# A change to a kernel

A Trainium2 kernel in Tile for eight cores. Each change is traced through the code before it is run; then its result is given, and at the end why.

## The inputs

From the reference program:

~~~python
kernel_name = 'mk_adj_preln_d2_adj_512_f85b59'
def setup_float32(seed: int = 0):
    np.random.seed(seed)
    _w = jnp.asarray
    def _rec_inputs():
        import jax
        import jax.numpy as jnp
        _gk = jax.random.key(0)
        x = -0.0003929 + 0.9999 * jax.random.normal(jax.random.fold_in(_gk, 1), (128, 128, 512), jnp.float32)
        _w = (1.0 + jnp.arange(128, dtype=jnp.float32)) ** -0.5
        _w = _w / _w.mean()
        _pij = jnp.clip(0.0625 * _w[:, None] * _w[None, :], 0.0, 1.0)
        _a = jax.random.uniform(jax.random.fold_in(_gk, 2), (128, 128)) < _pij
        _a = jnp.logical_or(_a, jnp.swapaxes(_a, -1, -2))
        _a = jnp.logical_or(_a, jnp.eye(128, dtype=bool))
        _af = _a.astype(jnp.float32)
        _af = _af * jax.random.uniform(jax.random.fold_in(_gk, 3), (128, 128), jnp.float32, 0.05, 1)
        adj = _af
        return x, adj
    x, adj = _rec_inputs()
    def _L0_gnn_setup():
        import jax, jax.numpy as jnp
        import numpy as np
        B, N, F_IN, F_OUT = (16, 2048, 512, 512)
        key = jax.random.key(0)
        k1, k2, k3 = jax.random.split(key, 3)
        x = jax.random.normal(k1, (B, N, F_IN), dtype=jnp.float32)
        adj = jax.random.uniform(k2, (N, N), dtype=jnp.float32)
        bound = np.sqrt(6.0 / F_OUT)
        weight = jax.random.uniform(k3, (F_IN, F_OUT), dtype=jnp.float32, minval=-bound, maxval=bound)
        bias = jnp.zeros((F_OUT,), dtype=jnp.float32)
        return {'x': x, 'adj': adj, 'weight': weight, 'bias': bias}
    _L0_gnn_all = _L0_gnn_setup()
    _L0_gnn_in = {k: v for k, v in _L0_gnn_all.items() if k in ('weight', 'bias', )}
    del _L0_gnn_all
    def _L1_gnn_setup():
        import jax, jax.numpy as jnp
        import numpy as np
        B, N, D, H = (4, 2048, 512, 8)
        HD = D // H
        key = jax.random.key(0)
        ks = jax.random.split(key, 10)
        x = jax.random.normal(ks[0], (B, N, D), dtype=jnp.float32)
        adj = (jax.random.uniform(ks[1], (N, N)) < 0.1).astype(jnp.float32)
        s = 1.0 / np.sqrt(D)
        Wq = jax.random.normal(ks[2], (D, D), dtype=jnp.float32) * s
        Wk = jax.random.normal(ks[3], (D, D), dtype=jnp.float32) * s
        Wv = jax.random.normal(ks[4], (D, D), dtype=jnp.float32) * s
        Wo = jax.random.normal(ks[5], (D, D), dtype=jnp.float32) * s
        bq = jnp.zeros((D,), jnp.float32)
        bk = jnp.zeros((D,), jnp.float32)
        bv = jnp.zeros((D,), jnp.float32)
        bo = jnp.zeros((D,), jnp.float32)
        return {'x': x, 'adj': adj, 'Wq': Wq, 'bq': bq, 'Wk': Wk, 'bk': bk, 'Wv': Wv, 'bv': bv, 'Wo': Wo, 'bo': bo}
    _L1_gnn_all = _L1_gnn_setup()
    _L1_gnn_in = {k: v for k, v in _L1_gnn_all.items() if k in ('Wq', 'bq', 'Wk', 'bk', 'Wv', 'bv', 'Wo', 'bo', )}
    del _L1_gnn_all
    return {
        "x": x,
        "adj": adj,
        "L0_gnn_weight": _L0_gnn_in["weight"],
        "L0_gnn_bias": _L0_gnn_in["bias"],
        "L1_gnn_Wq": _L1_gnn_in["Wq"],
        "L1_gnn_bq": _L1_gnn_in["bq"],
        "L1_gnn_Wk": _L1_gnn_in["Wk"],
        "L1_gnn_bk": _L1_gnn_in["bk"],
        "L1_gnn_Wv": _L1_gnn_in["Wv"],
        "L1_gnn_bv": _L1_gnn_in["bv"],
        "L1_gnn_Wo": _L1_gnn_in["Wo"],
        "L1_gnn_bo": _L1_gnn_in["bo"],
    }
def setup_inputs():
    return {k: jnp.asarray(v).astype(jnp.bfloat16) for k, v in setup_float32(0).items()}
~~~

## The kernel

This version passes the check below.

~~~python
from concourse import bass, mybir
from concourse.libnrt import (
    PhysicalAddress,
    get_dma_mask_from_physical,
    logical_to_physical_core_id,
)
from concourse.masks import make_identity
F32 = mybir.dt.float32
BF16 = mybir.dt.bfloat16
ALU = mybir.AluOpType
ACTF = mybir.ActivationFunctionType
POOL = mybir.EngineType.Pool
NC = 8
B, N, D, H, HD = 128, 128, 512, 8, 64
NB = B // NC
G = 4
C = D // 128
EPS = 1e-5
def input_shard_spec():
    return {"x": (("core_a", "core_b", "hbm"), None, None)}
def kernel(tc, ins, outs):
    nc = tc.nc
    out = outs[0]
    pid = nc.sync.partition_id()
    is0 = pid == 0
    def w_view(name):
        return ins[name][:, :].rearrange("(c p) o -> p c o", p=128)
    with (
        tc.sbuf_pool(name="const", bufs=1) as const,
        tc.sbuf_pool(name="recvp", bufs=1) as recvp,
        tc.sbuf_pool(name="xp", bufs=5) as xp,
        tc.sbuf_pool(name="work", bufs=2) as work,
        tc.sbuf_pool(name="grp", bufs=2) as grp,
        tc.sbuf_pool(name="small", bufs=8) as small,
        tc.psum_pool(name="psum", bufs=1) as psum,
    ):
        ND = 8
        recv = [
            nc.dram_tensor(f"recv{b}", [NC - 1, 128, D], BF16).ap()
            if b < ND
            else recvp.tile([128, NC - 1, D], BF16, name=f"recv{b}")[:]
            for b in range(NB)
        ]
        adj = const.tile([128, 128], BF16, name="adj")
        nc.sync.dma_start(out=adj[:], in_=ins["adj"][:, :])
        xt = []
        def load_x(b):
            t = xp.tile([128, D], BF16, name="x")
            nc.sync.dma_start(out=t[:], in_=ins["x"][b, :, :])
            return t
        xs = {b: load_x(b) for b in range(2)}
        wt = {}
        def load_w(key, name, eng):
            wt[key] = const.tile([128, C, D], BF16, name=key)
            eng.dma_start(out=wt[key][:], in_=w_view(name))
        load_w("w0", "L0_gnn_weight", nc.scalar)
        b0row = const.tile([1, D], BF16, name="b0row")
        borow = const.tile([1, D], BF16, name="borow")
        nc.scalar.dma_start(out=b0row[:], in_=ins["L0_gnn_bias"][None, :])
        nc.scalar.dma_start(out=borow[:], in_=ins["L1_gnn_bo"][None, :])
        colb = const.tile([128, 3, C], BF16, name="colb")
        with nc.allow_non_contiguous_dma(reason="three 512-element bias columns"):
            for j, nm in enumerate(("L1_gnn_bq", "L1_gnn_bk", "L1_gnn_bv")):
                nc.scalar.dma_start(
                    out=colb[:, j, :], in_=ins[nm].rearrange("(c p) -> p c", p=128)
                )
        load_w("wq", "L1_gnn_Wq", nc.sync)
        load_w("wk", "L1_gnn_Wk", nc.sync)
        load_w("wv", "L1_gnn_Wv", nc.sync)
        load_w("wo", "L1_gnn_Wo", nc.sync)
        identf = const.tile([128, 128], F32, name="identf")
        make_identity(nc, identf[:])
        ident = const.tile([128, 128], BF16, name="ident")
        nc.vector.tensor_copy(ident[:], identf[:])
        ones1 = const.tile([1, 128], BF16, name="ones1")
        nc.vector.memset(ones1[:], 1.0)
        mhalf = const.tile([128, 4], F32, name="mhalf")
        nc.vector.memset(mhalf[:], -0.5)
        colf = const.tile([128, 3, C], F32, name="colf")
        nc.vector.tensor_copy(colf[:], colb[:])
        deg = const.tile([128, 1], F32, name="deg")
        nc.vector.reduce_sum(deg[:], adj[:], axis=mybir.AxisListType.X)
        degc = const.tile([128, 1], F32, name="degc")
        nc.vector.tensor_scalar_max(degc[:], deg[:], 1e-37)
        gt = const.tile([128, 1], F32, name="gt")
        nc.vector.tensor_scalar(gt[:], deg[:], 0.0, None, ALU.is_gt)
        dis0 = const.tile([128, 1], F32, name="dis0")
        nc.gpsimd.tensor_tensor(dis0[:], degc[:], mhalf[:, 0:1], ALU.pow)
        dis = const.tile([128, 1], F32, name="dis")
        nc.vector.tensor_mul(dis[:], dis0[:], gt[:])
        an = const.tile([128, 128], F32, name="an")
        nc.vector.tensor_scalar(an[:], adj[:], dis[:], None, ALU.mult)
        atp = psum.tile([128, 128], F32, name="atp", tag="mm", bufs=3)
        nc.tensor.transpose(atp[:], an[:], identf[:])
        at = const.tile([128, 128], F32, name="at")
        nc.vector.tensor_scalar(at[:], atp[:], dis[:], None, ALU.mult)
        bias8 = const.tile([128, 128], F32, name="bias8")
        om = const.tile([128, 128], F32, name="om")
        nc.vector.tensor_scalar(om[:], adj[:], -1.0, 1.0, ALU.mult, ALU.add)
        nc.vector.tensor_scalar(bias8[:], om[:], -1.0e9, 8.0, ALU.mult, ALU.mult)
        b0p = psum.tile([128, D], F32, name="b0p", tag="mm", bufs=3)
        nc.tensor.matmul(b0p[:], lhsT=ones1[:], rhs=b0row[:], start=True, stop=True)
        b0bc = const.tile([128, D], F32, name="b0bc")
        nc.scalar.copy(b0bc[:], b0p[:])
        cbc = const.tile([128, D], F32, name="cbc")
        def make_cbc():
            bvb = const.tile([128, C, 128], BF16, name="bvb")
            nc.vector.tensor_copy(
                bvb[:], colb[:, 2, :].unsqueeze(2).to_broadcast((128, C, 128))
            )
            cp = psum.tile([128, D], F32, name="cp", tag="mm", bufs=3)
            for c in range(C):
                nc.tensor.matmul(
                    cp[:], lhsT=bvb[:, c, :], rhs=wt["wo"][:, c, :], start=c == 0, stop=False
                )
            nc.tensor.matmul(cp[:], lhsT=ones1[:], rhs=borow[:], start=False, stop=True)
            nc.scalar.copy(cbc[:], cp[:])
        NV = 8
        vts = [const.tile([128, H, HD + 1], BF16, name=f"v{i}") for i in range(NV)]
        for v in vts:
            nc.gpsimd.memset(v[:, :, HD : HD + 1], 1.0)
        x1cs = {}
        def stats(src):
            st = small.tile([128, 6], F32, name="st")
            nc.vector.bn_stats(st[:], src)
            mv = small.tile([128, 2], F32, name="mv")
            nc.vector.bn_aggr(mv[:], st[:])
            ve = small.tile([128, 1], F32, name="ve")
            nc.gpsimd.tensor_scalar_add(ve[:], mv[:, 1:2], EPS)
            rs = small.tile([128, 1], F32, name="rs")
            nc.gpsimd.tensor_tensor(rs[:], ve[:], mhalf[:, 0:1], ALU.pow)
            return mv, rs
        def gnn(b, h2T, bb):
            x = xs.pop(b)
            mv, rs = stats(x[:])
            ar = work.tile([128, 128], BF16, name="ar")
            nc.gpsimd.tensor_scalar(ar[:], at[:], rs[:], 1.0, ALU.mult, ALU.mult)
            h1 = work.tile([128, D], BF16, name="h1")
            nc.vector.tensor_scalar(h1[:], x[:], mv[:, 0:1], 0.0, ALU.subtract, ALU.max)
            ahp = psum.tile([128, C, 128], F32, name="ahp", tag="mm", bufs=3)
            for c in range(C):
                nc.tensor.matmul(
                    ahp[:, c, :], lhsT=h1[:, c * 128 : (c + 1) * 128], rhs=ar[:],
                    start=True, stop=True,
                )
            ahT = work.tile([128, C, 128], BF16, name="ahT")
            nc.scalar.copy(ahT[:], ahp[:])
            xb = work.tile([128, D], F32, name="xb")
            nc.gpsimd.tensor_tensor(xb[:], x[:], b0bc[:], ALU.add)
            x1p = psum.tile([128, D], F32, name="x1p", tag="mm", bufs=3)
            for c in range(C):
                nc.tensor.matmul(
                    x1p[:], lhsT=ahT[:, c, :], rhs=wt["w0"][:, c, :],
                    start=c == 0, stop=c == C - 1,
                )
            x1 = work.tile([128, D], F32, name="x1")
            nc.vector.tensor_add(x1[:], x1p[:], xb[:])
            mv2, rs2 = stats(x1[:])
            x1c = grp.tile([128, D], F32, name="x1c", bufs=9)
            nc.gpsimd.tensor_tensor(x1c[:], x1[:], cbc[:], ALU.add)
            x1cs[b] = x1c
            h2 = work.tile([128, D], BF16, name="h2")
            nc.vector.tensor_scalar(
                h2[:], x1[:], mv2[:, 0:1], rs2[:], ALU.subtract, ALU.mult
            )
            htp = psum.tile([128, C, 128], BF16, name="htp", tag="tr", bufs=2)
            for c in range(C):
                nc.tensor.transpose(
                    htp[:, c, :], h2[:, c * 128 : (c + 1) * 128], ident[:]
                )
            nc.scalar.activation(
                h2T[:, :, bb * 128 : (bb + 1) * 128], htp[:], ACTF.Relu
            )
        def qk(key, j, h2T, dst, oc):
            p = psum.tile([128, G * 128], F32, name="qkp", tag="mm", bufs=3)
            for c in range(C):
                nc.tensor.matmul(
                    p[:], lhsT=wt[key][:, c, oc * 128 : (oc + 1) * 128], rhs=h2T[:, c, :],
                    start=c == 0, stop=c == C - 1,
                )
            nc.scalar.activation(
                dst[:, oc, :], p[:], ACTF.Identity, bias=colf[:, j, oc : oc + 1]
            )
        def vproj(b, h2T, bb):
            vt = vts[b % NV]
            p = psum.tile([128, H, HD], F32, name="vp", tag="mm", bufs=3)
            for c in range(C):
                nc.tensor.matmul(
                    p[:].rearrange("p h d -> p (h d)"),
                    lhsT=h2T[:, c, bb * 128 : (bb + 1) * 128], rhs=wt["wv"][:, c, :],
                    start=c == 0, stop=c == C - 1,
                )
            nc.scalar.copy(vt[:, :, 0:HD], p[:])
        def attn(b, qT, kT, bb, cc):
            tok = slice(bb * 128, (bb + 1) * 128)
            nm = small.tile([128, H], F32, name="nm")
            pr = work.tile([128, H, 128], BF16, name="pr")
            sp = [
                psum.tile([128, C, 128], F32, name=f"sp{par}", tag="s", bufs=2)
                for par in range(2)
            ]
            for oc in range(C):
                for par in range(2):
                    half = slice(par * 64, par * 64 + 64)
                    nc.tensor.matmul(
                        sp[par][:, oc, :], lhsT=qT[half, oc, tok], rhs=kT[half, oc, tok],
                        start=True, stop=True,
                    )
            for par in range(2):
                for oc in range(C):
                    h = 2 * oc + par
                    nc.vector.tensor_tensor_reduce(
                        out=sp[par][:, oc, :], in0=sp[par][:, oc, :], in1=bias8[:],
                        scale=-0.125, scalar=3.0e38, op0=ALU.add, op1=ALU.min,
                        accum_out=nm[:, h : h + 1],
                    )
                    nc.scalar.activation(
                        pr[:, h, :], sp[par][:, oc, :], ACTF.Exp,
                        bias=nm[:, h : h + 1], scale=-1.0,
                    )
            ptp = psum.tile([128, H, 128], BF16, name="ptp", tag="tr", bufs=2)
            for h in range(H):
                nc.tensor.transpose(ptp[:, h, :], pr[:, h, :], ident[:])
            pT = work.tile([128, H, 128], BF16, name="pT")
            nc.scalar.copy(pT[:], ptp[:])
            vt = vts[b % NV]
            on = work.tile([128, H, HD], BF16, name="on")
            for q in range(2):
                op = psum.tile([128, 4, HD + 1], F32, name="op", tag="o", bufs=1)
                for j in range(4):
                    h = 4 * q + j
                    nc.tensor.matmul(
                        op[:, j, :], lhsT=pT[:, h, :], rhs=vt[:, h, :], start=True, stop=True
                    )
                rec = small.tile([128, 4, 1], F32, name="rec")
                nc.vector.reciprocal(rec[:], op[:, :, HD : HD + 1])
                nc.vector.tensor_mul(
                    on[:, 4 * q : 4 * q + 4, :], op[:, :, 0:HD],
                    rec[:].to_broadcast((128, 4, HD)),
                )
            otp = psum.tile([128, C, 128], BF16, name="otp", tag="tr", bufs=2)
            onf = on[:].rearrange("p h d -> p (h d)")
            for c in range(C):
                nc.tensor.transpose(otp[:, c, :], onf[:, c * 128 : (c + 1) * 128], ident[:])
            oT = work.tile([128, C, 128], BF16, name="oT")
            nc.scalar.copy(oT[:], otp[:])
            yp = psum.tile([128, D], F32, name="yp", tag="mm", bufs=3)
            for c in range(C):
                nc.tensor.matmul(
                    yp[:], lhsT=oT[:, c, :], rhs=wt["wo"][:, c, :],
                    start=c == 0, stop=c == C - 1,
                )
            y = work.tile([128, D], BF16, name="y", bufs=4)
            nc.vector.tensor_add(y[:], yp[:], x1cs.pop(b)[:])
            nc.sync.dma_start(out=out[b, :, :], in_=y[:], cond=is0)
            ship(b, y, cc)
        def ship(b, y, cc):
            for arm in tc.SwitchCoreId([POOL], n=128):
                rank = arm.logical % NC
                root_phys = logical_to_physical_core_id(arm.logical - rank, arm.node_id_4)
                root = PhysicalAddress.from_phys(root_phys, arm.node_id_4)
                if rank == 0:
                    if b == 0:
                        cc.wait_entry_barrier(synchronizes=[])
                    total = 0
                    for r in range(1, NC):
                        src = logical_to_physical_core_id(arm.logical + r, arm.node_id_4)
                        total += bin(get_dma_mask_from_physical(src, root_phys)).count("1")
                    cc.wait_inc(cc.sems[b], total, acquire=[recv[b]])
                else:
                    cc.remote_dma(
                        recv[b][rank - 1, :, :] if b < ND else recv[b][:, rank - 1, :],
                        y[:], remote_sem=cc.sems[b],
                        pid=root.pnc, routing_id=root.rid,
                        dma_engine_mask=get_dma_mask_from_physical(arm.pa.phys, root_phys),
                    )
            pat = "(r b) n d -> b r n d" if b < ND else "(r b) n d -> b n r d"
            ov = out[:, :, :].rearrange(pat, r=NC)[b]
            nc.sync.dma_start(
                out=ov[1:NC, :, :] if b < ND else ov[:, 1:NC, :], in_=recv[b], cond=is0
            )
        with tc.collective(
            replica_groups=[list(range(NC))],
            shared_outs=recv, sems=NB,
        ) as cc:
            prev = None
            for g in range(NB // G + 1):
                cur = None
                if g < NB // G:
                    h2T = grp.tile([128, C, G * 128], BF16, name="h2T")
                    qT = grp.tile([128, C, G * 128], BF16, name="qT")
                    kT = grp.tile([128, C, G * 128], BF16, name="kT")
                    cur = (g, h2T, qT, kT)
                for i in range(G):
                    if cur:
                        b = g * G + i
                        if b + 2 < NB:
                            xs[b + 2] = load_x(b + 2)
                        if b == 0:
                            make_cbc()
                        gnn(b, h2T, i)
                    if prev:
                        attn(prev[0] * G + i, prev[2], prev[3], i, cc)
                if cur:
                    for oc in range(C):
                        qk("wq", 0, h2T, qT, oc)
                        qk("wk", 1, h2T, kT, oc)
                    for i in range(G):
                        vproj(g * G + i, h2T, i)
                prev = cur
~~~

## The check

Each version is built for the chip and then run in the instruction-level simulator with its race detector on. The run must end, and the outputs must be finite and agree with the reference within bounds. A version can fail by a data race, a semaphore race, a deadlock, NaN or inf, wrong values, a read of memory that it has not written, or a refusal by the build. The simulator fills memory that was never written with NaN and refuses most reads of bytes that still belong to an earlier tile. Tile gives a tile its slot at its first write; tiles of one tag take their slots in the order in which the code first writes them, while other ready work may be reordered; a deadlock over slots is found when the kernel is built.

## Change 1, to the kernel above

~~~diff
--- before.py
+++ after.py
@@ -10,10 +10,13 @@
 ALU = mybir.AluOpType
 ACTF = mybir.ActivationFunctionType
 POOL = mybir.EngineType.Pool
+ENGINES = {
+    mybir.EngineType.PE, mybir.EngineType.DVE, mybir.EngineType.Activation, POOL,
+}
+GROUPS = (2, 4, 4, 4, 2)
 NC = 8
 B, N, D, H, HD = 128, 128, 512, 8, 64
 NB = B // NC
-G = 4
 C = D // 128
 EPS = 1e-5
 def input_shard_spec():
@@ -28,13 +31,13 @@
     with (
         tc.sbuf_pool(name="const", bufs=1) as const,
         tc.sbuf_pool(name="recvp", bufs=1) as recvp,
-        tc.sbuf_pool(name="xp", bufs=5) as xp,
+        tc.sbuf_pool(name="xp", bufs=1) as xp,
         tc.sbuf_pool(name="work", bufs=2) as work,
         tc.sbuf_pool(name="grp", bufs=2) as grp,
         tc.sbuf_pool(name="small", bufs=8) as small,
         tc.psum_pool(name="psum", bufs=1) as psum,
     ):
-        ND = 8
+        ND = 10
         recv = [
             nc.dram_tensor(f"recv{b}", [NC - 1, 128, D], BF16).ap()
             if b < ND
@@ -43,20 +46,28 @@
         ]
         adj = const.tile([128, 128], BF16, name="adj")
         nc.sync.dma_start(out=adj[:], in_=ins["adj"][:, :])
-        xt = []
-        def load_x(b):
-            t = xp.tile([128, D], BF16, name="x")
-            nc.sync.dma_start(out=t[:], in_=ins["x"][b, :, :])
-            return t
-        xs = {b: load_x(b) for b in range(2)}
+        xs = {}
+        def load_x(b, n):
+            t = xp.tile([128, n, D], BF16, name=f"x{b}")
+            nc.sync.dma_start(
+                out=t[:], in_=ins["x"][b : b + n, :, :].rearrange("b n d -> n b d")
+            )
+            for k in range(n):
+                xs[b + k] = t[:, k, :]
         wt = {}
         def load_w(key, name, eng):
             wt[key] = const.tile([128, C, D], BF16, name=key)
             eng.dma_start(out=wt[key][:], in_=w_view(name))
-        load_w("w0", "L0_gnn_weight", nc.scalar)
+        load_x(0, 1)
         b0row = const.tile([1, D], BF16, name="b0row")
         borow = const.tile([1, D], BF16, name="borow")
-        nc.scalar.dma_start(out=b0row[:], in_=ins["L0_gnn_bias"][None, :])
+        load_w("w0", "L0_gnn_weight", nc.scalar)
+        load_x(1, 1)
+        nc.sync.dma_start(out=b0row[:], in_=ins["L0_gnn_bias"][None, :])
+        load_x(2, 2)
+        load_w("wq", "L1_gnn_Wq", nc.scalar)
+        load_w("wk", "L1_gnn_Wk", nc.scalar)
+        load_w("wv", "L1_gnn_Wv", nc.sync)
         nc.scalar.dma_start(out=borow[:], in_=ins["L1_gnn_bo"][None, :])
         colb = const.tile([128, 3, C], BF16, name="colb")
         with nc.allow_non_contiguous_dma(reason="three 512-element bias columns"):
@@ -64,10 +75,10 @@
                 nc.scalar.dma_start(
                     out=colb[:, j, :], in_=ins[nm].rearrange("(c p) -> p c", p=128)
                 )
-        load_w("wq", "L1_gnn_Wq", nc.sync)
-        load_w("wk", "L1_gnn_Wk", nc.sync)
-        load_w("wv", "L1_gnn_Wv", nc.sync)
+        load_x(4, 4)
         load_w("wo", "L1_gnn_Wo", nc.sync)
+        load_x(8, 4)
+        load_x(12, 4)
         identf = const.tile([128, 128], F32, name="identf")
         make_identity(nc, identf[:])
         ident = const.tile([128, 128], BF16, name="ident")
@@ -77,7 +88,6 @@
         mhalf = const.tile([128, 4], F32, name="mhalf")
         nc.vector.memset(mhalf[:], -0.5)
         colf = const.tile([128, 3, C], F32, name="colf")
-        nc.vector.tensor_copy(colf[:], colb[:])
         deg = const.tile([128, 1], F32, name="deg")
         nc.vector.reduce_sum(deg[:], adj[:], axis=mybir.AxisListType.X)
         degc = const.tile([128, 1], F32, name="degc")
@@ -90,7 +100,7 @@
         nc.vector.tensor_mul(dis[:], dis0[:], gt[:])
         an = const.tile([128, 128], F32, name="an")
         nc.vector.tensor_scalar(an[:], adj[:], dis[:], None, ALU.mult)
-        atp = psum.tile([128, 128], F32, name="atp", tag="mm", bufs=3)
+        atp = psum.tile([128, 128], F32, name="atp", tag="mm")
         nc.tensor.transpose(atp[:], an[:], identf[:])
         at = const.tile([128, 128], F32, name="at")
         nc.vector.tensor_scalar(at[:], atp[:], dis[:], None, ALU.mult)
@@ -98,105 +108,137 @@
         om = const.tile([128, 128], F32, name="om")
         nc.vector.tensor_scalar(om[:], adj[:], -1.0, 1.0, ALU.mult, ALU.add)
         nc.vector.tensor_scalar(bias8[:], om[:], -1.0e9, 8.0, ALU.mult, ALU.mult)
-        b0p = psum.tile([128, D], F32, name="b0p", tag="mm", bufs=3)
+        b0p = psum.tile([128, D], F32, name="b0p", tag="mm")
         nc.tensor.matmul(b0p[:], lhsT=ones1[:], rhs=b0row[:], start=True, stop=True)
         b0bc = const.tile([128, D], F32, name="b0bc")
         nc.scalar.copy(b0bc[:], b0p[:])
         cbc = const.tile([128, D], F32, name="cbc")
-        def make_cbc():
-            bvb = const.tile([128, C, 128], BF16, name="bvb")
-            nc.vector.tensor_copy(
-                bvb[:], colb[:, 2, :].unsqueeze(2).to_broadcast((128, C, 128))
-            )
-            cp = psum.tile([128, D], F32, name="cp", tag="mm", bufs=3)
-            for c in range(C):
-                nc.tensor.matmul(
-                    cp[:], lhsT=bvb[:, c, :], rhs=wt["wo"][:, c, :], start=c == 0, stop=False
-                )
-            nc.tensor.matmul(cp[:], lhsT=ones1[:], rhs=borow[:], start=False, stop=True)
-            nc.scalar.copy(cbc[:], cp[:])
         NV = 8
         vts = [const.tile([128, H, HD + 1], BF16, name=f"v{i}") for i in range(NV)]
         for v in vts:
             nc.gpsimd.memset(v[:, :, HD : HD + 1], 1.0)
-        x1cs = {}
-        def stats(src):
+        def mm(shape, name):
+            return psum.tile(shape, F32, name=name, tag="mm", bufs=3)
+        def make_cbc():
+            nc.vector.tensor_copy(colf[:], colb[:])
+            bvb = const.tile([128, C, 128], BF16, name="bvb")
+            nc.vector.tensor_copy(
+                bvb[:], colb[:, 2, :].unsqueeze(2).to_broadcast((128, C, 128))
+            )
+            cp = mm([128, D], "cp")
+            for c in range(C):
+                nc.tensor.matmul(
+                    cp[:], lhsT=bvb[:, c, :], rhs=wt["wo"][:, c, :], start=c == 0, stop=False
+                )
+            nc.tensor.matmul(cp[:], lhsT=ones1[:], rhs=borow[:], start=False, stop=True)
+            nc.scalar.copy(cbc[:], cp[:])
+        T = {}
+        def bn(src, key):
             st = small.tile([128, 6], F32, name="st")
             nc.vector.bn_stats(st[:], src)
             mv = small.tile([128, 2], F32, name="mv")
             nc.vector.bn_aggr(mv[:], st[:])
+            T[key] = mv
+        def rstd(mv):
             ve = small.tile([128, 1], F32, name="ve")
             nc.gpsimd.tensor_scalar_add(ve[:], mv[:, 1:2], EPS)
             rs = small.tile([128, 1], F32, name="rs")
             nc.gpsimd.tensor_tensor(rs[:], ve[:], mhalf[:, 0:1], ALU.pow)
-            return mv, rs
-        def gnn(b, h2T, bb):
-            x = xs.pop(b)
-            mv, rs = stats(x[:])
-            ar = work.tile([128, 128], BF16, name="ar")
+            return rs
+        def ln1_dve(j):
+            bn(xs[j], ("mv1", j))
+            mv = T["mv1", j]
+            h1 = T["h1", j] = work.tile([128, D], BF16, name="h1")
+            nc.vector.tensor_scalar(h1[:], xs[j], mv[:, 0:1], 0.0, ALU.subtract, ALU.max)
+        def ln1_pool(j):
+            rs = rstd(T.pop(("mv1", j)))
+            ar = T["ar", j] = work.tile([128, 128], BF16, name="ar")
             nc.gpsimd.tensor_scalar(ar[:], at[:], rs[:], 1.0, ALU.mult, ALU.mult)
-            h1 = work.tile([128, D], BF16, name="h1")
-            nc.vector.tensor_scalar(h1[:], x[:], mv[:, 0:1], 0.0, ALU.subtract, ALU.max)
-            ahp = psum.tile([128, C, 128], F32, name="ahp", tag="mm", bufs=3)
+        def xb_pool(j):
+            xb = T["xb", j] = work.tile([128, D], F32, name="xb")
+            nc.gpsimd.tensor_tensor(xb[:], xs[j], b0bc[:], ALU.add)
+        def ah_pe(j):
+            h1, ar = T.pop(("h1", j)), T.pop(("ar", j))
+            ahp = T["ahp", j] = mm([128, C, 128], "ahp")
             for c in range(C):
                 nc.tensor.matmul(
                     ahp[:, c, :], lhsT=h1[:, c * 128 : (c + 1) * 128], rhs=ar[:],
                     start=True, stop=True,
                 )
-            ahT = work.tile([128, C, 128], BF16, name="ahT")
-            nc.scalar.copy(ahT[:], ahp[:])
-            xb = work.tile([128, D], F32, name="xb")
-            nc.gpsimd.tensor_tensor(xb[:], x[:], b0bc[:], ALU.add)
-            x1p = psum.tile([128, D], F32, name="x1p", tag="mm", bufs=3)
+        def ah_act(j):
+            ahT = T["ahT", j] = work.tile([128, C, 128], BF16, name="ahT")
+            nc.scalar.copy(ahT[:], T.pop(("ahp", j))[:])
+        def w0_pe(j):
+            ahT = T.pop(("ahT", j))
+            x1p = T["x1p", j] = mm([128, D], "x1p")
             for c in range(C):
                 nc.tensor.matmul(
                     x1p[:], lhsT=ahT[:, c, :], rhs=wt["w0"][:, c, :],
                     start=c == 0, stop=c == C - 1,
                 )
-            x1 = work.tile([128, D], F32, name="x1")
-            nc.vector.tensor_add(x1[:], x1p[:], xb[:])
-            mv2, rs2 = stats(x1[:])
-            x1c = grp.tile([128, D], F32, name="x1c", bufs=9)
-            nc.gpsimd.tensor_tensor(x1c[:], x1[:], cbc[:], ALU.add)
-            x1cs[b] = x1c
-            h2 = work.tile([128, D], BF16, name="h2")
+        def x1_dve(j):
+            x1 = T["x1", j] = work.tile([128, D], BF16, name="x1", bufs=4)
+            nc.vector.tensor_add(x1[:], T.pop(("x1p", j))[:], T.pop(("xb", j))[:])
+            bn(x1[:], ("mv2", j))
+        def ln2_pool(j):
+            T["rs2", j] = rstd(T["mv2", j])
+        def x1c_pool(j):
+            x1c = T["x1c", j] = work.tile([128, D], F32, name="x1c", bufs=11)
+            nc.gpsimd.tensor_tensor(x1c[:], T.pop(("x1", j))[:], cbc[:], ALU.add)
+        def h2_dve(j):
+            mv, rs = T.pop(("mv2", j)), T.pop(("rs2", j))
+            h2 = T["h2", j] = work.tile([128, D], BF16, name="h2")
             nc.vector.tensor_scalar(
-                h2[:], x1[:], mv2[:, 0:1], rs2[:], ALU.subtract, ALU.mult
-            )
-            htp = psum.tile([128, C, 128], BF16, name="htp", tag="tr", bufs=2)
+                h2[:], T["x1", j][:], mv[:, 0:1], rs[:], ALU.subtract, ALU.mult
+            )
+        def ht_pe(j):
+            h2 = T.pop(("h2", j))
+            htp = T["htp", j] = psum.tile([128, C, 128], BF16, name="htp", tag="tr")
             for c in range(C):
                 nc.tensor.transpose(
                     htp[:, c, :], h2[:, c * 128 : (c + 1) * 128], ident[:]
                 )
+        def ht_act(j):
+            k, bb = where[j]
+            if bb == 0:
+                w = GROUPS[k] * 128
+                T["h2T", k] = grp.tile([128, C, w], BF16, name="h2T")
+                T["qT", k] = grp.tile([128, C, w], BF16, name="qT")
+                T["kT", k] = grp.tile([128, C, w], BF16, name="kT")
             nc.scalar.activation(
-                h2T[:, :, bb * 128 : (bb + 1) * 128], htp[:], ACTF.Relu
-            )
-        def qk(key, j, h2T, dst, oc):
-            p = psum.tile([128, G * 128], F32, name="qkp", tag="mm", bufs=3)
+                T["h2T", k][:, :, bb * 128 : (bb + 1) * 128], T.pop(("htp", j))[:], ACTF.Relu
+            )
+        def qk_pe(k, which, oc):
+            key = ("wq", "wk")[which]
+            h2T = T["h2T", k]
+            p = T["qkp", k, which, oc] = mm([128, GROUPS[k] * 128], "qkp")
             for c in range(C):
                 nc.tensor.matmul(
                     p[:], lhsT=wt[key][:, c, oc * 128 : (oc + 1) * 128], rhs=h2T[:, c, :],
                     start=c == 0, stop=c == C - 1,
                 )
+        def qk_act(k, which, oc):
             nc.scalar.activation(
-                dst[:, oc, :], p[:], ACTF.Identity, bias=colf[:, j, oc : oc + 1]
-            )
-        def vproj(b, h2T, bb):
-            vt = vts[b % NV]
-            p = psum.tile([128, H, HD], F32, name="vp", tag="mm", bufs=3)
+                T[("qT", "kT")[which], k][:, oc, :], T.pop(("qkp", k, which, oc))[:],
+                ACTF.Identity, bias=colf[:, which, oc : oc + 1],
+            )
+        def v_pe(b):
+            k, bb = where[b]
+            p = T["vp", b] = mm([128, H, HD], "vp")
             for c in range(C):
                 nc.tensor.matmul(
                     p[:].rearrange("p h d -> p (h d)"),
-                    lhsT=h2T[:, c, bb * 128 : (bb + 1) * 128], rhs=wt["wv"][:, c, :],
+                    lhsT=T["h2T", k][:, c, bb * 128 : (bb + 1) * 128], rhs=wt["wv"][:, c, :],
                     start=c == 0, stop=c == C - 1,
                 )
-            nc.scalar.copy(vt[:, :, 0:HD], p[:])
-        def attn(b, qT, kT, bb, cc):
+        def v_act(b):
+            nc.scalar.copy(vts[b % NV][:, :, 0:HD], T.pop(("vp", b))[:])
+        def s_pe(b):
+            k, bb = where[b]
+            qT, kT = T["qT", k], T["kT", k]
             tok = slice(bb * 128, (bb + 1) * 128)
-            nm = small.tile([128, H], F32, name="nm")
-            pr = work.tile([128, H, 128], BF16, name="pr")
-            sp = [
-                psum.tile([128, C, 128], F32, name=f"sp{par}", tag="s", bufs=2)
+            sp = T["sp", b] = [
+                psum.tile([128, C, 128], F32, name=f"sp{par}", tag=f"s{par}")
                 for par in range(2)
             ]
             for oc in range(C):
@@ -206,55 +248,72 @@
                         sp[par][:, oc, :], lhsT=qT[half, oc, tok], rhs=kT[half, oc, tok],
                         start=True, stop=True,
                     )
-            for par in range(2):
-                for oc in range(C):
-                    h = 2 * oc + par
-                    nc.vector.tensor_tensor_reduce(
-                        out=sp[par][:, oc, :], in0=sp[par][:, oc, :], in1=bias8[:],
-                        scale=-0.125, scalar=3.0e38, op0=ALU.add, op1=ALU.min,
-                        accum_out=nm[:, h : h + 1],
-                    )
-                    nc.scalar.activation(
-                        pr[:, h, :], sp[par][:, oc, :], ACTF.Exp,
-                        bias=nm[:, h : h + 1], scale=-1.0,
-                    )
-            ptp = psum.tile([128, H, 128], BF16, name="ptp", tag="tr", bufs=2)
+            T["nm", b] = small.tile([128, H], F32, name="nm")
+            T["pr", b] = work.tile([128, H, 128], BF16, name="pr")
+        def hd_of(n):
+            return 2 * (n % 4) + n // 4, n // 4, n % 4
+        def max_dve(b, n):
+            h, par, oc = hd_of(n)
+            s = T["sp", b][par][:, oc, :]
+            nc.vector.tensor_tensor_reduce(
+                out=s, in0=s, in1=bias8[:], scale=-0.125, scalar=3.0e38,
+                op0=ALU.add, op1=ALU.min, accum_out=T["nm", b][:, h : h + 1],
+            )
+        def exp_act(b, n):
+            h, par, oc = hd_of(n)
+            nc.scalar.activation(
+                T["pr", b][:, h, :], T["sp", b][par][:, oc, :], ACTF.Exp,
+                bias=T["nm", b][:, h : h + 1], scale=-1.0,
+            )
+        def pt_pe(b):
+            pr = T.pop(("pr", b))
+            ptp = T["ptp", b] = psum.tile([128, H, 128], BF16, name="ptp", tag="tr")
             for h in range(H):
                 nc.tensor.transpose(ptp[:, h, :], pr[:, h, :], ident[:])
-            pT = work.tile([128, H, 128], BF16, name="pT")
-            nc.scalar.copy(pT[:], ptp[:])
-            vt = vts[b % NV]
-            on = work.tile([128, H, HD], BF16, name="on")
-            for q in range(2):
-                op = psum.tile([128, 4, HD + 1], F32, name="op", tag="o", bufs=1)
-                for j in range(4):
-                    h = 4 * q + j
-                    nc.tensor.matmul(
-                        op[:, j, :], lhsT=pT[:, h, :], rhs=vt[:, h, :], start=True, stop=True
-                    )
+        def pt_act(b):
+            pT = T["pT", b] = work.tile([128, H, 128], BF16, name="pT")
+            nc.scalar.copy(pT[:], T.pop(("ptp", b))[:])
+        def pv_pe(b):
+            pT, vt = T.pop(("pT", b)), vts[b % NV]
+            op = T["op", b] = [
+                psum.tile([128, 4, HD + 1], F32, name=f"op{q}", tag=f"o{q}") for q in range(2)
+            ]
+            for h in range(H):
+                nc.tensor.matmul(
+                    op[h // 4][:, h % 4, :], lhsT=pT[:, h, :], rhs=vt[:, h, :],
+                    start=True, stop=True,
+                )
+        def norm_dve(b):
+            on = T["on", b] = work.tile([128, H, HD], BF16, name="on")
+            for q, op in enumerate(T.pop(("op", b))):
                 rec = small.tile([128, 4, 1], F32, name="rec")
                 nc.vector.reciprocal(rec[:], op[:, :, HD : HD + 1])
                 nc.vector.tensor_mul(
                     on[:, 4 * q : 4 * q + 4, :], op[:, :, 0:HD],
                     rec[:].to_broadcast((128, 4, HD)),
                 )
-            otp = psum.tile([128, C, 128], BF16, name="otp", tag="tr", bufs=2)
-            onf = on[:].rearrange("p h d -> p (h d)")
+        def ot_pe(b):
+            onf = T.pop(("on", b))[:].rearrange("p h d -> p (h d)")
+            otp = T["otp", b] = psum.tile([128, C, 128], BF16, name="otp", tag="tr")
             for c in range(C):
                 nc.tensor.transpose(otp[:, c, :], onf[:, c * 128 : (c + 1) * 128], ident[:])
-            oT = work.tile([128, C, 128], BF16, name="oT")
-            nc.scalar.copy(oT[:], otp[:])
-            yp = psum.tile([128, D], F32, name="yp", tag="mm", bufs=3)
+        def ot_act(b):
+            oT = T["oT", b] = work.tile([128, C, 128], BF16, name="oT")
+            nc.scalar.copy(oT[:], T.pop(("otp", b))[:])
+        def wo_pe(b):
+            oT = T.pop(("oT", b))
+            yp = T["yp", b] = mm([128, D], "yp")
             for c in range(C):
                 nc.tensor.matmul(
                     yp[:], lhsT=oT[:, c, :], rhs=wt["wo"][:, c, :],
                     start=c == 0, stop=c == C - 1,
                 )
-            y = work.tile([128, D], BF16, name="y", bufs=4)
-            nc.vector.tensor_add(y[:], yp[:], x1cs.pop(b)[:])
+        def y_dve(b):
+            y = T["y", b] = work.tile([128, D], BF16, name="y", bufs=4)
+            nc.vector.tensor_add(y[:], T.pop(("yp", b))[:], T.pop(("x1c", b))[:])
             nc.sync.dma_start(out=out[b, :, :], in_=y[:], cond=is0)
-            ship(b, y, cc)
-        def ship(b, y, cc):
+        def ship(b, cc):
+            y = T.pop(("y", b))
             for arm in tc.SwitchCoreId([POOL], n=128):
                 rank = arm.logical % NC
                 root_phys = logical_to_physical_core_id(arm.logical - rank, arm.node_id_4)
@@ -279,32 +338,121 @@
             nc.sync.dma_start(
                 out=ov[1:NC, :, :] if b < ND else ov[:, 1:NC, :], in_=recv[b], cond=is0
             )
+        where, first = {}, []
+        for k, n in enumerate(GROUPS):
+            first.append(len(where))
+            for bb in range(n):
+                where[len(where)] = (k, bb)
+        def slot(cc, att, gnn, units, s_next, pre):
+            def unit_pe(u):
+                for f, a in units[u]:
+                    (v_pe if f == "v" else qk_pe)(*a)
+            def unit_act(u):
+                for f, a in units[u]:
+                    (v_act if f == "v" else qk_act)(*a)
+            hj = T.get("h_pending")
+            if att is not None:
+                pt_pe(att)
+            if T.get("y_pending") is not None:
+                y_dve(T["y_pending"])
+            if hj is not None:
+                ln2_pool(hj)
+            if att is not None:
+                pt_act(att)
+            unit_pe(0)
+            if hj is not None:
+                h2_dve(hj)
+            unit_act(0)
+            if att is not None:
+                pv_pe(att)
+            if pre is not None:
+                ln1_dve(pre)
+                ln1_pool(pre)
+            if hj is not None:
+                ht_pe(hj)
+                ht_act(hj)
+            if s_next is not None:
+                s_pe(s_next)
+            if att is not None:
+                norm_dve(att)
+            exps = list(range(H)) if s_next is not None else []
+            def e(n):
+                for _ in range(n):
+                    if exps:
+                        max_dve(s_next, exps[0])
+                        exp_act(s_next, exps.pop(0))
+            unit_pe(1)
+            e(2)
+            unit_act(1)
+            if gnn is not None:
+                ah_pe(gnn)
+                ah_act(gnn)
+            e(2)
+            if att is not None:
+                ot_pe(att)
+                ot_act(att)
+            unit_pe(2)
+            e(2)
+            unit_act(2)
+            if gnn is not None:
+                w0_pe(gnn)
+            e(2)
+            if att is not None:
+                wo_pe(att)
+            if gnn is not None:
+                x1_dve(gnn)
+            if T.get("y_pending") is not None:
+                ship(T["y_pending"], cc)
+            if pre is not None:
+                xb_pool(pre)
+            for j in T.get("c_pending", [])[:-1]:
+                x1c_pool(j)
+                T["c_pending"].remove(j)
+            if gnn is not None:
+                T.setdefault("c_pending", []).append(gnn)
+            T["y_pending"] = att
+            T["h_pending"] = gnn
         with tc.collective(
             replica_groups=[list(range(NC))],
             shared_outs=recv, sems=NB,
-        ) as cc:
-            prev = None
-            for g in range(NB // G + 1):
-                cur = None
-                if g < NB // G:
-                    h2T = grp.tile([128, C, G * 128], BF16, name="h2T")
-                    qT = grp.tile([128, C, G * 128], BF16, name="qT")
-                    kT = grp.tile([128, C, G * 128], BF16, name="kT")
-                    cur = (g, h2T, qT, kT)
-                for i in range(G):
-                    if cur:
-                        b = g * G + i
-                        if b + 2 < NB:
-                            xs[b + 2] = load_x(b + 2)
-                        if b == 0:
-                            make_cbc()
-                        gnn(b, h2T, i)
-                    if prev:
-                        attn(prev[0] * G + i, prev[2], prev[3], i, cc)
-                if cur:
-                    for oc in range(C):
-                        qk("wq", 0, h2T, qT, oc)
-                        qk("wk", 1, h2T, kT, oc)
-                    for i in range(G):
-                        vproj(g * G + i, h2T, i)
-                prev = cur
+        ) as cc, tc.manual_schedule(engines=ENGINES):
+            ln1_dve(0)
+            ln1_pool(0)
+            xb_pool(0)
+            gnn_q = list(range(NB))
+            NGR = len(GROUPS)
+            for k in range(-1, NGR + 1):
+                atts = list(range(first[k - 1], first[k - 1] + GROUPS[k - 1])) if k >= 1 else []
+                gnns = (
+                    list(range(first[k + 1], first[k + 1] + GROUPS[k + 1]))
+                    if k + 1 < NGR else []
+                )
+                vs, qks = [], []
+                if 0 <= k < NGR:
+                    vs = [("v", (first[k] + bb,)) for bb in range(GROUPS[k])]
+                    qks = [("qk", (k, w, oc)) for oc in range(C) for w in range(2)]
+                ns = max(len(atts), len(gnns), 1)
+                places = [(s, u) for s in range(ns) for u in range(3)]
+                units = {p: [] for p in places}
+                if qks:
+                    units[0, 0].append(vs[0])
+                    rest = qks + vs[1:]
+                    slots = places[1:]
+                    for n, u in enumerate(rest):
+                        units[slots[min(n * len(slots) // len(rest), len(slots) - 1)]].append(u)
+                for s in range(ns):
+                    att = atts[s] if s < len(atts) else None
+                    gnn = gnns[s] if s < len(gnns) else None
+                    s_next = None
+                    if att is not None and s + 1 < len(atts):
+                        s_next = att + 1
+                    elif s == ns - 1 and 0 <= k < NGR:
+                        s_next = first[k]
+                    pre = gnn + 1 if gnn is not None and gnn + 1 < NB else None
+                    if k == -1 and s == 1:
+                        make_cbc()
+                    slot(cc, att, gnn, [units[s, u] for u in range(3)], s_next, pre)
+            for j in T.get("c_pending", []):
+                x1c_pool(j)
+            y_dve(T["y_pending"])
+            ship(T["y_pending"], cc)
~~~

### Trace

1. Hunks in order.
- Header: adds `ENGINES` and `GROUPS = (2, 4, 4, 4, 2)`, drops `G`.
- Pools: `xp` goes to `bufs=1`; `ND` goes from 8 to 10, so ten `recv` buffers are in DRAM and six in SBUF.
- Loads: six x tiles under separate names; reordered weight loads on `nc.scalar` and `nc.sync`; the `colf` copy moves into `make_cbc`.
- `atp` and `b0p` lose `bufs=3` under tag `mm`; the `mm()` helper keeps it.
- `gnn`, `qk`, `vproj` and `attn` become stage functions passing tiles through `T`; `x1` becomes bf16 with 4 slots; `x1c` gets 11; `tr` becomes 1 slot; `s` splits into `s0`/`s1`; `o` splits into `o0`/`o1`.
- New `slot` driver under `tc.manual_schedule(engines=ENGINES)`.

2. Loads. `load_x(b, n)` fills `[128, n, D]` from `rearrange("b n d -> n b d")`: dim 0 is 128 partitions, later dims stay in the row, and the last dim is contiguous. The calls (0,1), (1,1), (2,2), (4,4), (8,4), (12,4) set `xs[0]` to `xs[15]` once each. The names differ, so no slot is reused. All 16 rows take 16 KiB per partition, against 5 KiB before. `recvp` shrinks by 2 × 7168 bytes, so net growth there is small.

3. `recv` with `ND = 10`. `ship` selects `[rank - 1, :, :]` or `[:, rank - 1, :]` and the store pattern by the same `b < ND`. Items 8 and 9 change form in all three places together, so the shapes agree.

4. PSUM banks: `mm` 3, `tr` 1, `s0` 1, `s1` 1, `o0` 1, `o1` 1, which is 8 of 8. `ptp` is 8 × 128 × 2 = 2048 bytes, one bank; `op` is 4 × 65 × 4 = 1040 bytes. The total fits if `mm` counts as 3. Does the bare `tag="mm"` on `atp` and `b0p`, where the pool default is 1, change that? The printed lines do not show how the builder reconciles two `bufs` values under one tag. A ninth bank or a refusal would be fatal; a count of 3 is harmless. This stays an open risk.

5. Group plan by hand. `first = [0, 2, 6, 10, 14]`.
- k=-1: gnns 0,1, ns=2.
- k=0: gnns 2..5, ns=4.
- k=1: atts 0,1, gnns 6..9.
- k=2: atts 2..5, gnns 10..13.
- k=3: atts 6..9, gnns 14,15.
- k=4: atts 10..13.
- k=5: atts 14,15, ns=2.

6. Is every q/k chunk written before `s_pe(first[k])`? That call comes in slot 3, after unit 0. For groups of 2, `rest` has 9 entries over 11 places; the last qk is n=7, 77//9 = 8, so `places[9]` = (3,0), whose `unit_act(0)` precedes `s_pe`. For groups of 4, `rest` has 11 entries and n=7 lands on `places[8]` = (2,2). Both are in time, the first with nothing to spare.

7. Is `h2T` complete before qk? The last gnn of a group is still `h_pending` on entering slot (k,0). There `unit_pe(0)` runs only `vs[0]`, which reads columns 0:128, written one slot or more earlier because every group has at least 2 members. `ht_act(hj)` precedes `unit_pe(1)`, the first qk. `T["h2T", k]` is created at `bb == 0` before any use.

8. Does any v tile change while still needed? `vts[b % 8]`: in k=2, v 6..9 write tiles 6,7,0,1 while atts use 2..5; item 1 finished in k=1 slot 1. In k=3, writes go to 2..5 while atts use 6,7,0,1. In k=4, writes go to 6,7 and atts use 2..5. In k=1, v 2..5 do not meet 0,1. Each att's last v unit is complete in the preceding k. Disjoint throughout.

9. Slot deadlock under fixed order, the main suspicion: is each old tile's last reader issued before the new tile's first write?
- `tr`: `pt_pe`/`pt_act`, `ht_pe`/`ht_act`, `ot_pe`/`ot_act` strictly alternate, so one slot is enough.
- `s0`, `s1`: all eight exps finish in the slot of `s_pe` (four `e(2)`), before the next slot's `s_pe`.
- `o0`, `o1`: `norm_dve` is in the same slot as `pv_pe`.
- `mm`: each place holds at most one unit and its act comes before the next mm tile that matters; at the end of a slot `x1p` and `yp` are both live, then `x1_dve` frees one, and `y_dve` frees `yp` before the next `unit_pe(0)`. The peak is 2 of 3. With one slot, `wo_pe` would wait on `x1_dve`, traced after it.

10. `work` tiles. `h1` and `ar`: the pair for `pre` is written while gnn's is live, 2 of 2; gnn's `ah_pe` frees it in the same slot, before the following `pre`. `xb_pool(pre)` comes after `x1_dve(gnn)`. `pr` is read by `pt_pe(att)` before the next exps write a new one.

11. `x1` and `x1c`. Could `x1c_pool` pop `x1` before `h2_dve` reads it? The loop over `c_pending[:-1]` excludes the previous slot's gnn, so item j pops two gnn slots later, after `h2_dve(j)`. Live `x1` peaks at 3 of 4. Item 15 stays pending until the final `x1c_pool`, ahead of the final `y_dve(15)`. Item 14 is done in k=4 slot 0, and its `y_dve` comes in k=5 slot 1. Live `x1c` peaks near 7 of 11. The iteration runs over a slice copy, so the removal does not disturb it.

12. `colf` and `cbc`. `make_cbc` runs at k=-1, s=1, before the first `x1c_pool(0)` (k=0, s=0) and before the first `qk_act`. Its readers are all traced later, and `wo`, `borow` and `colb` are loaded above it.

13. `grp` tiles, two slots. `h2T[k]` is first written in iteration k-1, when `h2T[k-2]` was last read in k-2. `qT[k]` is written in k; `qT[k-2]` was last read in k-1. The widths 256 and 512 share a tag sized to the larger.

14. Collective. `ship(b)` runs in the slot after `att=b`, items 0 to 15 in order, with `y_pending` set to None when a slot has no att, so nothing ships twice; 15 ships at the end. Root's Pool waits for peers, whose Pool work never waits on root's later work. Each `recv[b]` and `cc.sems[b]` is used once. `y` has 4 slots and its readers are traced before reuse.

15. Operands. Pool ops `rstd`, `ar`, `xb`, `x1c` touch SBUF only, as the Trainium skill's PSUM page demands when it bars GpSimd from PSUM. `x1` in bf16 goes to SBUF, from a VectorE add with one PSUM input, within that page's limit. Rounding `x1` costs about 2^-9 relative, comparable to the bf16 `y`; its LayerNorm is already rounded to bf16 in `h2`.

16. Weighing. Every stage order followed by hand is a valid serial order, so engines held to it cannot form a cycle if `mm` has three slots. The riskiest access is `s_pe(0)` reading `qT`/`kT` in k=0 slot 3, closed by `unit_act(0)` coming before it. The remaining doubt is the mixed `bufs` on `mm`, whose treatment is not shown. The forecast is a pass with that reservation.

Verdict before the run: it passes the check (chance of passing: 70 in 100).

### Result

The version was refused by the build.

~~~text
AssertionError: In a pool, same tags must have the same bufs, align_bytes and offset, but bufs 3 != 1 or align_bytes 32 != 32 or offset None != None for mm
~~~

## Trying a fix

Step 4 of the trace named this risk: the change leaves `atp` and `b0p` with a bare `tag="mm"`, so they take the pool default of 1, while `mm()` asks for 3. The message's `bufs 3 != 1 ... for mm` is that pair; align_bytes 32 and offset None agree. Both tiles need `bufs=3` back.

~~~diff
--- before.py
+++ after.py
@@ -101,5 +101,5 @@
         an = const.tile([128, 128], F32, name="an")
         nc.vector.tensor_scalar(an[:], adj[:], dis[:], None, ALU.mult)
-        atp = psum.tile([128, 128], F32, name="atp", tag="mm")
+        atp = psum.tile([128, 128], F32, name="atp", tag="mm", bufs=3)
         nc.tensor.transpose(atp[:], an[:], identf[:])
         at = const.tile([128, 128], F32, name="at")
@@ -109,5 +109,5 @@
         nc.vector.tensor_scalar(om[:], adj[:], -1.0, 1.0, ALU.mult, ALU.add)
         nc.vector.tensor_scalar(bias8[:], om[:], -1.0e9, 8.0, ALU.mult, ALU.mult)
-        b0p = psum.tile([128, D], F32, name="b0p", tag="mm")
+        b0p = psum.tile([128, D], F32, name="b0p", tag="mm", bufs=3)
         nc.tensor.matmul(b0p[:], lhsT=ones1[:], rhs=b0row[:], start=True, stop=True)
         b0bc = const.tile([128, D], F32, name="b0bc")
~~~

Every tile under `mm` now asks for 3 slots, and the other tags each keep one count, `x1` 4, `x1c` 11 and `y` 4 included. PSUM comes to 3 + 1 + 1 + 1 + 1 + 1 = 8 banks of 8. The refusal came before scheduling, so a slot deadlock under the fixed order or an SBUF overflow may still be hidden; the counts in the trace speak against a deadlock, which leaves a pass likely. Chance of passing: 77 in 100.

The patched version passed the check.

The run confirms the pairing of counts as the fault: with `bufs=3` on `atp` and `b0p` the version passes in the simulator, though it was not run on a chip. No slot deadlock or SBUF overflow lay behind the refusal. The patch cures the fault for the check, adds no order and gives up nothing of the change. Its two hunks were run together, so neither is proven alone, and no other `mm` tile needs mending.

## Why change 1 failed

The rule that decides the case is the builder's own: within one pool, tiles of one tag must have the same `bufs`, `align_bytes` and `offset`, and a tile that names no `bufs` takes the pool's default, here from `tc.psum_pool(name="psum", bufs=1)`. In the earlier passing kernel every `mm` tile carried its own `bufs=3`, which is what protected the two lines.

On a chip. The build refuses this version, so no program exists and nothing reaches a chip.

The trace in hindsight. Step 4 had the right lines and let them go. It asked whether the bare `tag="mm"` matters, then left it as "an open risk", and step 16 forecast a pass. The diff itself gave the warning: it takes the count off two tiles and keeps it in `mm()`. One tag shares one set of slots, and every `mm` tile of the passing kernel repeated `bufs=3` over a pool default of 1, so a disagreement should have weighed far more.

The `mm` count of step 9 holds: at most two `mm` tiles are live at once, `x1p` from `w0_pe` and `yp` from `wo_pe`. Four smaller statements are wrong. Step 2 speaks of net growth, but `xp` gains 11 KiB per partition and `recvp` loses 14 KiB, so together they shrink by 3 KiB. Step 7 says that the last gnn of a group is still pending on entering slot (k,0), but item 15 is transposed in k=3 slot 2, because the last group has two members and k=3 has four slots. Step 11 puts the `x1c` of item 14 in k=4 slot 0; `c_pending` is [14, 15] in k=3 slot 2, so it is made there. Its `x1c` peak of 7 is right by a recount. Step 14 says that the root's Pool waits for the peers, which is too wide: outside `cc.wait_entry_barrier` it does not wait for what they send, since `cc.wait_inc` as called here only declares the count and holds no engine; the later store that reads `recv[b]` is what waits for that. None of these bears on the result, and the patched version passed with the same schedule.

To carry over. When a change touches `bufs=` or the tag of some tiles, or the pool's default, list every tile of each tag concerned in that pool with its effective count, the pool's default included, and treat any difference as a refusal. The same holds for a difference in `align_bytes` or `offset`.
